# A change to a kernel

A Trainium2 kernel in Tile. Each change is traced through the code before it is run; then its result is given, and at the end why.

## The inputs

The reference program's inputs, by name, type and shape:

~~~text
x: float32 [8, 64, 64, 192]
L0_conv_W_in: float32 [768, 192]
L0_conv_conv_w: float32 [384, 1, 3, 3]
L0_conv_conv_b: float32 [384]
L0_conv_x_proj_weight: float32 [2, 70, 384]
L0_conv_A_logs: float32 [12]
L0_conv_Ds: float32 [12]
L0_conv_dt_bias: float32 [12]
L0_conv_init_states: float32 [12, 64, 32]
L0_conv_W_out: float32 [192, 384]
L0_conv_W1: float32 [768, 192]
L0_conv_b1: float32 [768]
L0_conv_W2: float32 [192, 768]
L0_conv_b2: float32 [192]
L1_conv_bn1_g: float32 [96]
L1_conv_bn1_b: float32 [96]
L1_conv_bn1_m: float32 [96]
L1_conv_bn1_v: float32 [96]
L1_conv_bn2_g: float32 [96]
L1_conv_bn2_b: float32 [96]
L1_conv_bn2_m: float32 [96]
L1_conv_bn2_v: float32 [96]
L1_conv_bn3_g: float32 [96]
L1_conv_bn3_b: float32 [96]
L1_conv_bn3_m: float32 [96]
L1_conv_bn3_v: float32 [96]
L1_conv_conv1_w: float32 [3, 3, 96, 96]
L1_conv_conv1_b: float32 [96]
L1_conv_conv2_w: float32 [3, 3, 96, 96]
L1_conv_conv2_b: float32 [96]
L1_conv_conv3_w: float32 [1, 1, 96, 96]
L1_conv_conv3_b: float32 [96]
L1_conv_ln_g: float32 [96]
L1_conv_ln_b: float32 [96]
L1_conv_in_proj_w: float32 [384, 96]
L1_conv_conv2d_w: float32 [3, 3, 1, 192]
L1_conv_conv2d_b: float32 [192]
L1_conv_x_proj_w: float32 [4, 38, 192]
L1_conv_dt_proj_w: float32 [4, 192, 6]
L1_conv_dt_proj_b: float32 [4, 192]
L1_conv_A_logs: float32 [4, 192, 16]
L1_conv_Ds: float32 [4, 192]
L1_conv_out_norm_g: float32 [192]
L1_conv_out_norm_b: float32 [192]
L1_conv_out_proj_w: float32 [96, 192]
~~~

## The kernel

This version passes the check below. Parts that the changes do not touch are left out, as marked.

~~~python
from contextlib import ExitStack
import concourse.bass as bass
import concourse.tile as tile
from concourse import mybir
from concourse.bass import ds
from concourse.masks import make_identity, make_upper_triangular
from concourse._compat import with_exitstack
F32 = mybir.dt.float32
BF16 = mybir.dt.bfloat16
AF = mybir.ActivationFunctionType
ALU = mybir.AluOpType
PSUM = bass.MemoryType.PSUM
DRAM = bass.MemoryType.DRAM
HH = WW = 64
L = HH * WW
# ... lines 16 to 24 left out
S = 64
Q = 2 * S
NC = L // Q
GC = 8
# ... lines 29 to 31 left out
LC = 1024
# ... lines 33 to 51 left out
class Shared:
    def __init__(self, tc):
        self.tc, self.nc, self.pin = tc, tc.nc, tc.keep_in_program_order
# ... lines 55 to 57 left out
    def one(self, name):
# ... lines 59 to 66 left out
    def pool(self, name, bufs=1):
        return self.tc.tile_pool(name=name, bufs=bufs, side="right")
    def exp_again(self):
        self.pin(self.nc.scalar.preload_act_table_set("natural_log_exp_and_others"))
def setup(cx, cp, dp, p0, p1):
# ... lines 72 to 82 left out
    after = cp.tile([128, 128], F32, tag="after", name="after")
# ... lines 84 to 107 left out
    nc.scalar.activation(k["neg_a0"], k["neg_a0"], AF.Exp)
# ... lines 109 to 140 left out
    nc.scalar.activation(k["neg_a"], k["neg_a"], AF.Exp)
# ... lines 142 to 158 left out
    for n, v in (("eps", 1e-5), ("one", 1.0), ("minus", -1.0)):
        k[n] = cp.tile([128, 1], F32, tag=n, name=n)
        nc.gpsimd.memset(k[n], v)
    for i, bias in (("1", None), ("2", "conv1_b"), ("3", "conv2_b")):
        g, b, m, v = (const(p1[f"bn{i}_{n}"].unsqueeze(1), [CH, 1], f"bn{i}_{n}") for n in "gbmv")
        nc.scalar.activation(v, v, AF.Sqrt, bias=k["eps"][:CH])
        nc.vector.reciprocal(v, v)
        nc.vector.tensor_mul(g, g, v)
        if bias is None:
            nc.vector.tensor_scalar_mul(m, m, -1.0)
        else:
            cb = const(p1[bias].unsqueeze(1), [CH, 1], bias)
# ... lines 171 to 176 left out
    for n, c0, c1 in (("xa", 0, 128), ("xb", 128, DI), ("za", DI, DI + 128), ("zb", DI + 128, 2 * DI)):
        ps = cx.one("ps_b")
# ... lines 179 to 218 left out
def among(gen, calls):
    calls = list(calls)
    for n, cost in enumerate(gen):
# ... lines 222 to 244 left out
def depthwise(cx, pss, diags, pad):
    nc, pin = cx.nc, cx.pin
    for t, (dy, dx) in enumerate(TAPS):
        for i, (ps, diag) in enumerate(zip(pss, diags)):
# ... lines 249 to 258 left out
    cx.pin(cx.nc.sync.dma_start(out=tiles[0], in_=src[0:128]))
    yield None
    for i in range(2):
        cx.pin(cx.nc.sync.dma_start(out=tiles[1][64 * i : 64 * (i + 1)], in_=src[128:C]))
    yield None
def product(cx, outs, weight, cols, xa, xbs):
    nc, pin = cx.nc, cx.pin
    for out, x in zip(outs, xa):
        pin(nc.tensor.matmul(out, lhsT=weight[0][:, cols], rhs=x, start=True, stop=False))
    for b, (out, x) in enumerate(zip(outs, xbs)):
        pin(nc.tensor.matmul(out, lhsT=weight[1][64 * b : 64 * (b + 1), cols], rhs=x, start=False, stop=True))
def conv0(cx, x):
    nc, pin, k = cx.nc, cx.pin, cx.k
    NP, R2 = NB // 2, 2 * RB
    with cx.pool("cw0") as wp, cx.pool("v0", 2) as vp:
        first = [wp.tile([n, WW], F32, tag=f"first{n}", name=f"first{n}") for n in (128, 64)]
        pin(nc.sync.dma_start(out=first[0], in_=x[0:128, 0:WW]))
        pin(nc.sync.dma_start(out=first[1], in_=x[128:C, 0:WW]))
# ... lines 277 to 279 left out
        def load(p):
# ... lines 281 to 285 left out
            for b, n in enumerate((na, nb)):
# ... lines 287 to 294 left out
        def project(p, j):
            pad = pads[j]
            cols = slice(j * 128, (j + 1) * 128)
            if p == 0:
                ps = cx.one("ps_in")
# ... lines 300 to 306 left out
            pss = [cx.one("ps_in") for b in range(2)]
            xa, xb = xts[p]
            product(
                cx, [ps[:, : n * WW] for ps, n in zip(pss, ns)], w_in, cols,
                [xa[:, b * RB * WW : (b * RB + n) * WW] for b, n in enumerate(ns)],
                [xb[64 * b : 64 * (b + 1), : n * WW] for b, n in enumerate(ns)],
            )
            yield 1.8
            for b, n in enumerate(ns):
                rows_in(j, pss[b], n, 2 + b * RB)
            yield 1.8
        def convolve(p, j):
            pss = [cx.one("ps_cv") for i in range(2)]
            yield from depthwise(cx, pss, [diag[0:64, j], diag[64:128, j]], pads[j])
            for i, ps in enumerate(pss):
                xc = xcs[p, 2 * j + i] = vp.tile([128, 512], F32, tag="xc", name="xc", bufs=7)
                pin(nc.scalar.activation(xc, ps, AF.Silu, bias=k["cb"][:, 2 * j + i : 2 * j + i + 1]))
            cx.exp_again()
        def turn(p, q):
            here = slice(q * 128, (q + 1) * 128)
            xo = vp.tile([128, 2, INNER0], F32, tag="xo", name="xo", bufs=3)
            po = vp.tile([128, 2, 2 * NP0], F32, tag="po", name="po")
            for g in range(2):
                ps = cx.one("ps_x")
                for i in range(3):
                    pin(nc.tensor.transpose(ps[:, i * 128 : (i + 1) * 128], xcs[p, 3 * g + i][:, here], k["ident"]))
                pin(nc.scalar.copy(
                    xo[:, :, g * 192 : (g + 1) * 192].rearrange("t b (i c) -> t b i c", i=3),
                    ps[:, : 3 * 128].rearrange("t (i b c) -> t b i c", b=2, c=64),
                ))
                yield 0.6
            pss = [cx.one("ps_p") for b in range(2)]
            for i in range(2 * NJ):
                for b in range(2):
                    side = slice(64 * b, 64 * (b + 1))
                    pin(nc.tensor.matmul(
                        pss[b][:, : 2 * NP0], lhsT=xcs[p, i][side, here], rhs=xp[side, i, :],
                        start=i == 0, stop=i == 2 * NJ - 1,
                    ))
                if i % 3 == 2:
                    yield 1.4
            for b in range(2):
                pin(nc.scalar.copy(po[:, b, :], pss[b][:, : 2 * NP0]))
            yield None
            for rows, t in ((k["xrows"], xo), (k["prows"].rearrange("l k m -> l (k m)"), po)):
                at = p * R2 * WW
                dst = rows[at : at + R2 * WW].rearrange("(b q t) c -> q t b c", b=2, t=128)[q]
                pin(nc.sync.dma_start(out=dst, in_=t))
        w_in = tile_split(wp, "w_in", INNER0)
        yield from load_split(cx, w_in, k["p0_w_in"][:, :INNER0])
        load(0)
        yield None
        pads = [wp.tile([128, R2 + 2, PW], F32, tag=f"pad{j}", name=f"pad{j}") for j in range(NJ)]
        diag = wp.tile([128, NJ, 9, 64], F32, tag="diag", name="diag")
        for j in range(NJ):
            pin(nc.sync.dma_start(out=diag[:, j], in_=k["diag0"][:, j]))
            yield None
        xp = wp.tile([128, 2 * NJ, 2 * NP0], F32, tag="xp0", name="xp0")
        for i in range(2):
            pin(nc.sync.dma_start(
                out=xp[64 * i : 64 * (i + 1)], in_=k["p0_xp"].rearrange("(j p) k m -> p j (k m)", p=64)
            ))
        yield from pause(2)
        for j in range(NJ):
            pin(nc.gpsimd.memset(pads[j], 0.0))
        yield from pause(2)
        load(1)
        yield from pause(2)
        load(1)
        for j in range(NJ):
            yield from project(0, j)
        for p in range(NP):
            for j in range(NJ):
                yield from convolve(p, j)
                if p + 1 < NP and j > 0:
                    yield from project(p + 1, j - 1)
            if p + 1 < NP:
                yield from project(p + 1, NJ - 1)
                if p + 2 < NP:
                    load(p + 2)
            for q in range(4):
                yield from turn(p, q)
def ssd(cx):
    nc, pin, k = cx.nc, cx.pin, cx.k
    K2 = 2 * NH
    chunks = [slice(i * S, (i + 1) * S) for i in range(2)]
    states_of = [slice(d * N0, (d + 1) * N0) for d in range(2)]
    def flat(ap):
        return ap.rearrange("p h c -> p (h c)")
    with cx.pool("g0", 2) as gp, cx.pool("s0", 2) as sp:
        H = sp.tile([2 * N0, NH, HP], F32, tag="H", name="H", bufs=4)
        pin(nc.sync.dma_start(out=H, in_=k["p0_h0"].rearrange("n (h p) -> n h p", p=HP)))
        state = {0: H}
        groups, st = {}, {}
        def group(g):
            both = gp.tile([128, GC, 2, 2, N0], F32, tag="both", name="both")
            raw = gp.tile([128, GC, 2, NH], F32, tag="raw", name="raw")
            for d in range(2):
                for i, (at, dims) in enumerate(token_rows(k["prows"], d, g * GC, GC)):
                    def rows(col, n):
                        return bass.AP(k["prows"].tensor, k["prows"].offset + at + d * NP0 + col, dims + [[1, n]])
                    for bc in range(2):
# ... lines 409 to 434 stand in the diff
            yield
            upto = gp.tile([128, GC * K2], F32, tag="upto", name="upto")
            toend = gp.tile([128, GC * K2], F32, tag="toend", name="toend")
            for out, w in ((upto, k["tri"]), (toend, k["after"])):
                ps = cx.one("ps_u")
                pin(nc.tensor.matmul(ps[:, : GC * K2], lhsT=w, rhs=da, start=True, stop=True))
                pin(nc.scalar.activation(out, ps[:, : GC * K2], AF.Exp))
            over = gp.tile([2 * N0, 2, GC, NH], F32, tag="over", name="over")
            ps = cx.one("ps_o")
            for i in range(2):
                for d in range(2):
                    pin(nc.tensor.matmul(
                        ps[states_of[d], i * GC * NH : (i + 1) * GC * NH], lhsT=k["ones"][:, i, :],
                        rhs=da.rearrange(by_chunk, k=K2)[:, :, d * NH : (d + 1) * NH], start=True, stop=True,
                    ))
            pin(nc.scalar.activation(over.rearrange("p i c h -> p (i c h)"), ps[: 2 * N0, : 2 * GC * NH], AF.Exp))
            yield
            pin(nc.gpsimd.tensor_mul(toend, toend, dt))
            groups[g] = both, over, *(t.rearrange(by_chunk, k=K2) for t in (dt, da, upto, toend))
        coming = group(0)
        for n in (8, 2, 2, 3, 2):
            next(coming)
            yield from pause(n)
        next(coming, None)
        coming = None
        def fetch(c):
            nonlocal coming
            if c % GC == 1 and c // GC + 1 < NC // GC:
                coming = group(c // GC + 1)
            if coming is not None:
                next(coming, None)
            da = groups[c // GC][3]
            R = sp.tile([128, K2, S], F32, tag="R", name="R", bufs=1)
            pin(nc.gpsimd.tensor_mul(R, bcast(k["upto"], 1, K2), bcast(da[:, c % GC, :], 2, S)))
            st[c] = {"R": R}
            yield 0.0
        def decays(c):
            both = groups[c // GC][0]
            X = sp.tile([128, 2, NH, HP], F32, tag="X", name="X")
            pin(nc.sync.dma_start(out=flat(X[:, 0]), in_=k["xrows"][c * Q : (c + 1) * Q]))
            for i, (at, dims) in enumerate(token_rows(k["xrows"], 1, c, 1)):
                src = bass.AP(k["xrows"].tensor, k["xrows"].offset + at, [dims[0], [1, INNER0]])
                pin(nc.sync.dma_start(out=flat(X[chunks[i], 1]), in_=src))
            ps = cx.one("ps_t")
            for i in range(2):
                pin(nc.tensor.transpose(
                    ps[: 2 * N0, i * Q : (i + 1) * Q], both[:, c % GC, i].rearrange("p d n -> p (d n)"), k["ident"]
                ))
            yield 0.6
            bc = sp.tile([2 * N0, 2, Q], F32, tag="bc", name="bc")
            pin(nc.scalar.copy(bc.rearrange("p i t -> p (i t)"), ps[: 2 * N0, : 2 * Q]))
            M = sp.tile([128, 2, NH, S], F32, tag="M", name="M")
            R = st[c].pop("R")
            for d in range(2):
                ps = cx.one("ps_d")[:, : NH * S]
                pin(nc.tensor.matmul(ps, lhsT=k["after"], rhs=flat(R[:, d * NH : (d + 1) * NH, :]), start=True, stop=False))
                pin(nc.tensor.matmul(ps, lhsT=k["ident16"], rhs=flat(k["hide"]), start=False, stop=True))
                if d == 1:
                    pin(nc.scalar.activation(flat(M[:, 0]), ahead, AF.Exp))
                yield 1.0
                ahead = ps
            pin(nc.scalar.activation(flat(M[:, 1]), ahead, AF.Exp))
            st[c].update(X=X, bc=bc, M=M)
        def weigh(c):
            _, over, dt, _, _, toend = groups[c // GC]
            X, bc, M = (st[c][v] for v in ("X", "bc", "M"))
            pss = [cx.one("ps_g")[:, :S] for d in range(2)]
            for i, here in enumerate(chunks):
                for d, nd in enumerate(states_of):
                    pin(nc.tensor.matmul(pss[d][here], lhsT=bc[nd, 0, here], rhs=bc[nd, 1, here], start=True, stop=True))
            heads = "p d h c -> p (d h) c"
            Hm = sp.tile([2 * N0, NH, HP], F32, tag="H", name="Hm", bufs=4)
            pin(nc.gpsimd.tensor_mul(Hm, state[c], bcast(over[:, 0, c % GC, :], 2, HP)))
            xw = sp.tile([128, 2, NH, HP], F32, tag="xw", name="xw", bufs=1)
            pin(nc.gpsimd.tensor_mul(xw.rearrange(heads), X.rearrange(heads), bcast(toend[:, c % GC, :], 2, HP)))
            yield 0.4
            yield None
            for d in range(2):
                pin(nc.vector.tensor_mul(M[:, d], M[:, d], bcast(pss[d], 1, NH)))
            dtx = sp.tile([128, 2, NH, HP], F32, tag="dtx", name="dtx", bufs=1)
            pin(nc.gpsimd.tensor_mul(dtx.rearrange(heads), X.rearrange(heads), bcast(dt[:, c % GC, :], 2, HP)))
            st[c].update(dtx=dtx, xw=xw, Hm=Hm)
        def outputs(c):
            both, over, _, _, upto, _ = groups[c // GC]
            X, bc, M, xw, dtx, Hm = (st[c].pop(v) for v in ("X", "bc", "M", "xw", "dtx", "Hm"))
            pss = [cx.one("ps_s")[: 2 * N0, :INNER0] for i in range(2)]
            for i, here in enumerate(chunks):
                for d, nd in enumerate(states_of):
                    pin(nc.tensor.matmul(
                        pss[i][nd], lhsT=both[here, c % GC, 0, d, :], rhs=flat(xw[here, d]), start=True, stop=True
# ... lines 525 to 527 left out
            ps = pss[0].rearrange("p (h c) -> p h c", c=HP)
            pin(nc.vector.tensor_add(Hm, ps, Hm))
            Hn = sp.tile([2 * N0, NH, HP], F32, tag="H", name="Hn", bufs=4)
            pin(nc.gpsimd.tensor_mul(Hn, Hm, bcast(over[:, 1, c % GC, :], 2, HP)))
# ... lines 532 to 535 left out
            psh = [cx.one("ps_h")[:, :INNER0] for d in range(2)]
            for i, here in enumerate(chunks):
                for d, nd in enumerate(states_of):
                    pin(nc.tensor.matmul(
                        psh[d][here], lhsT=bc[nd, 1, here], rhs=flat((H, Hm)[i][nd]), start=True, stop=True
# ... lines 541 to 543 left out
            ps = pss[1].rearrange("p (h c) -> p h c", c=HP)
            pin(nc.vector.tensor_add(Hn, ps, Hn))
            yo = sp.tile([128, 2, NH, HP], F32, tag="yo", name="yo")
            for d in range(2):
                ps = psh[d].rearrange("p (h c) -> p h c", c=HP)
                pin(nc.vector.tensor_mul(yo[:, d], ps, bcast(upto[:, c % GC, d * NH : (d + 1) * NH], 2, HP)))
            psy = [cx.one("ps_y")[:, :INNER0] for d in range(2)]
            for d in range(2):
                for h in range(NH):
                    for here in chunks:
                        pin(nc.tensor.matmul(
                            psy[d][here, h * HP : (h + 1) * HP], lhsT=M[here, d, h, :], rhs=dtx[here, d, h, :],
                            start=True, stop=d == 1,
                        ))
                    if d == 0:
                        for here in chunks:
                            pin(nc.tensor.matmul(
                                psy[d][here, h * HP : (h + 1) * HP], lhsT=k["skip0"][here, h, :], rhs=X[here, d, h, :],
# ... lines 562 to 568 left out
        def store(c):
# ... lines 570 to 573 left out
            for i, (at, dims) in enumerate(token_rows(y[1], 1, c, 1)):
# ... lines 575 to 578 left out
def mlp0(cx, x, x1):
    nc, pin, k = cx.nc, cx.pin, cx.k
# ... lines 581 to 584 left out
    with cx.pool("mw0") as wp, cx.pool("m0", 2) as mp:
        gT = wp.tile([128, 2, NJ, T], F32, tag="gT", name="gT")
        h1 = wp.tile([128, NF, 2, T], F32, tag="h1", name="h1")
        tiles = (slice(0, 2), slice(2, 3))
        xs, ys, os = {}, {}, {}
        def both(a, b):
            return [a[:, here] for here in blocks], [b[low] for low in lows]
        def loads(i):
            xs[i] = mp.tile([128, 2 * T], F32, tag="xa", name="xa"), mp.tile([128, T], F32, tag="xb", name="xb")
            ys[i] = [[], []]
            def load_x():
                a, b = xs[i]
                pin(nc.sync.dma_start(out=a, in_=x[0:128, i * 2 * T : (i + 1) * 2 * T]))
                for v, low in enumerate(lows):
                    pin(nc.sync.dma_start(out=b[low], in_=x[128:C, (2 * i + v) * T : (2 * i + v + 1) * T]))
            def load_y(v, d):
                t = mp.tile([128, 2, INNER0], F32, tag=f"y{d}", name=f"y{d}", bufs=4 - 2 * d)
# ... lines 602 to 608 left out
        def gate(i):
            for js in tiles:
                pss = [cx.one("ps_z") for b in range(2)]
                n = js.stop - js.start
                for j in range(n):
                    at = slice(j * T, (j + 1) * T)
                    cols = slice((js.start + j) * 128, (js.start + j + 1) * 128)
                    product(cx, [ps[:, at] for ps in pss], w_z, cols, *both(*xs[i]))
                    if j + 1 < n:
                        yield 1.8
                for b, ps in enumerate(pss):
# ... lines 620 to 623 left out
            cx.exp_again()
        def turn(i):
            for b, (y, _) in enumerate(ys.pop(i)):
                pss = []
                for js in tiles:
                    ps = cx.one("ps_t")
# ... lines 630 to 633 left out
                    pss.append(ps)
                yield 1.2
                yield None
                for js, ps in zip(tiles, pss):
                    g = gT[:, b, js, :].rearrange("p j t -> p (j t)")
                    pin(nc.vector.tensor_mul(g, ps[:, : (js.stop - js.start) * T], g))
        def narrow(weight, n, rhs, psa, psb):
# ... lines 641 to 643 left out
            for f in range(n):
                for b, low in enumerate(lows):
# ... lines 646 to 649 left out
        def project(i):
# ... lines 651 to 653 left out
            psa, psb = (cx.one("ps_o") for v in range(2))
# ... lines 655 to 659 left out
        def expand(i):
            for f in range(0, NF, 2):
                pss = [cx.one("ps_h") for b in range(2)]
                for n in range(2):
                    at = slice(n * T, (n + 1) * T)
                    cols = slice((f + n) * 128, (f + n + 1) * 128)
                    product(cx, [ps[:, at] for ps in pss], w1, cols, *both(*os[i]))
                    if n == 0:
                        yield 1.8
                for n in range(2):
                    for b, ps in enumerate(pss):
                        pin(nc.scalar.activation(
                            h1[:, f + n, b, :], ps[:, n * T : (n + 1) * T], AF.Silu, bias=k["b1"][:, f + n : f + n + 1]
                        ))
                if f == NF - 2:
                    cx.exp_again()
                yield 1.8
        def contract(i):
            oa, ob = os.pop(i)
            psa, psb = (cx.one("ps_m") for v in range(2))
# ... lines 680 to 686 left out
            for v, low in enumerate(lows):
                pin(nc.sync.dma_start(out=x1[128:C, (2 * i + v) * T : (2 * i + v + 1) * T], in_=ob[low]))
        w_z, w1 = (tile_split(wp, n, m) for n, m in (("w_z", INNER0), ("w1", HID)))
        w_out = wp.tile([128, NJ, C], F32, tag="w_out", name="w_out")
        w2 = wp.tile([128, NF, C], F32, tag="w2", name="w2")
# ... lines 692 to 695 left out
        pin(nc.sync.dma_start(out=w_out, in_=k["p0_w_out"].rearrange("(j p) m -> p j m", p=128)))
# ... lines 697 to 700 left out
        pin(nc.sync.dma_start(out=w2, in_=k["p0_w2"].rearrange("(f p) m -> p f m", p=128)))
# ... lines 702 to 716 left out
def conv_branch(cx, xl, short, out, side=None):
    nc, pin, k = cx.nc, cx.pin, cx.k
    with cx.pool("cw1") as wp, cx.pool("a1", 2) as ap:
        pads = [[wp.tile([CH, RB + 2, PW], F32, tag=f"p{c}{i}", name=f"p{c}{i}") for i in range(2)] for c in range(2)]
        xs, ys, os, shs, ws = {}, {}, {}, {}, []
        def conv(ps, pad, w):
            for t, (dy, dx) in enumerate(TAPS):
# ... lines 724 to 736 left out
        def scale(r):
# ... lines 738 to 741 left out
            pin(nc.scalar.activation(
                pad[:, lo:hi, 1 : 1 + WW], xs.pop(r)[:, lo:hi, :], AF.Identity, scale=k["s1"], bias=k["t1"]
            ))
            yield 0.0
        def first(r):
            if r + 2 < NB:
                load(r + 2)
            ps = cx.one("ps_c1")[:CH]
# ... lines 750 to 754 left out
            pin(nc.scalar.activation(pad[:, 1 : 1 + RB, 1 : 1 + WW], psv, AF.Relu, scale=k["s2"], bias=k["t2"]))
            if r > 0:
                pin(nc.scalar.activation(above[:, 1 + RB, 1 : 1 + WW], psv[:, 0, :], AF.Relu, scale=k["s2"], bias=k["t2"]))
# ... lines 758 to 761 left out
        def second(r):
            ps = cx.one("ps_c2")[:CH]
            yield from conv(ps, pads[1][r % 2], ws[1])
            ys[r] = ap.tile([CH, 512], F32, tag="y", name="y")
            pin(nc.scalar.activation(ys[r], ps, AF.Relu, scale=k["s3"], bias=k["t3"]))
            yield 1.2
        def third(r):
            ps = cx.one("ps_c3")[:CH]
            pin(nc.tensor.matmul(ps, lhsT=k["conv3_w"], rhs=ys.pop(r), start=True, stop=True))
            os[r] = ap.tile([CH, 512], F32, tag="o", name="o")
            pin(nc.scalar.activation(os[r], ps, AF.Relu, bias=k["conv3_b"]))
# ... lines 773 to 782 left out
        for n in ("conv1_w", "conv2_w"):
            w = wp.tile([CH, 9, CH], F32, tag=n, name=n)
# ... lines 785 to 793 left out
        cx.side = side
        yield from in_turn(range(NB), scale, first, wait, second, third, add, store)
        while cx.aside():
            yield None
def center(cx, sb, xs, means):
    nc, pin = cx.nc, cx.pin
    n = max(x.shape[0] for x in xs)
    ps = cx.one("ps_mean")
    for i, (x, m) in enumerate(zip(xs, means)):
# ... lines 803 to 806 left out
    for i, x in enumerate(xs):
        pin(nc.vector.tensor_sub(x, x, ps[: x.shape[0]]))
    yield None
    for i, x in enumerate(xs):
# ... lines 811 to 814 left out
def normalize(cx, sb, xs, squares, means):
    nc, pin = cx.nc, cx.pin
    n = max(x.shape[0] for x in xs)
    ps = cx.one("ps_var")
    for i, (x, m) in enumerate(zip(squares, means)):
        pin(nc.tensor.matmul(ps[:n], lhsT=m, rhs=x, start=i == 0, stop=i == len(xs) - 1))
    pin(nc.scalar.activation(ps[:n], ps[:n], AF.Ln, bias=cx.k["eps"][:n]))
    pin(nc.scalar.activation(ps[:n], ps[:n], AF.Exp, scale=-0.5))
# ... lines 823 to 826 left out
def scan_inputs(cx, xr, xn, u):
    nc, pin, k = cx.nc, cx.pin, cx.k
    parts = (("a", 0, 128), ("b", 128, DI))
    R2 = 2 * RB
    with cx.pool("dw") as wp, cx.pool("b1", 2) as bp:
        diag, pads = {}, {}
        for n, c0, c1 in parts:
            size = c1 - c0
            pads[n] = [wp.tile([size, R2 + 2, PW], F32, tag=f"p{n}{i}", name=f"p{n}{i}") for i in range(2)]
        xs, us, sqs = {}, {}, {}
        def load(r):
            xs[r] = bp.tile([CH, 512], F32, tag="xt", name="xt", bufs=5)
# ... lines 839 to 845 left out
        def project(r):
            x = xs.pop(r)
            pin(nc.sync.dma_start(out=xn[:, r * 512 : (r + 1) * 512], in_=x))
            for n, c0, c1 in parts:
                size = c1 - c0
                ps = cx.one("ps_in")[:size]
# ... lines 852 to 854 left out
                bias = k["bias_x" + n][:size]
# ... lines 856 to 858 left out
                pin(nc.scalar.activation(pad[:, at : at + RB, 1 : 1 + WW], psv, AF.Identity, bias=bias))
                if r > 0 and r % 2 == 0:
                    pin(nc.scalar.activation(above[:, 1 + R2, 1 : 1 + WW], psv[:, 0, :], AF.Identity, bias=bias))
# ... lines 862 to 865 left out
        def convolve(r):
            n, groups = (("a", (0, 1)), ("b", (2,)))[r % 2]
            pss = [cx.one("ps_cv") for i in groups]
            yield from depthwise(cx, pss, [diag[n][64 * i : 64 * (i + 1)] for i in range(len(groups))], pads[n][r // 2 % 2])
            us[r] = []
            for i, ps in zip(groups, pss):
                o = bp.tile([128, 512], F32, tag="u", name="u", bufs=5)
                pin(nc.scalar.activation(o, ps, AF.Silu, bias=k["dwb"][:, i : i + 1]))
                us[r].append((i, o))
            cx.exp_again()
# ... lines 876 to 884 left out
        for n, c0, c1 in parts:
            diag[n] = wp.tile([c1 - c0, 9, 64], F32, tag="diag" + n, name="diag" + n)
# ... lines 887 to 893 left out
def transposed(cx, u):
    nc, pin = cx.nc, cx.pin
    with cx.pool("t1") as tp:
        wholes = []
        for n, src in enumerate((u[0], u[2][0:64])):
            wholes.append(tp.tile([src.shape[0], L], F32, tag=f"whole{n}", name=f"whole{n}"))
        def load(n, q):
            here = slice(q * L // 4, (q + 1) * L // 4)
            pin(nc.sync.dma_start(out=wholes[n][:, here], in_=(u[0], u[2][0:64])[n][:, here]))
# ... lines 903 to 906 left out
        for whole, dst in zip(wholes, (u[1], u[2][64:128])):
            for q in range(4):
                w0 = q * WW // 4
                part = tp.tile([whole.shape[0], L // 4], F32, tag="part", name="part", bufs=3)
# ... lines 911 to 918 left out
        pin(nc.sync.dma_start(out=front[0][0], in_=front.pop(0)[1]))
def scan_sums(cx, y, u):
    nc, pin, k = cx.nc, cx.pin, cx.k
# ... lines 922 to 927 left out
    with cx.pool("t2") as tp:
# ... lines 929 to 931 left out
        ):
            whole = tp.tile([128, L], F32, tag="whole", name="whole")
            for q in range(4):
                here = cols(q, L // 4)
                pin(nc.sync.dma_start(out=whole[:size, here], in_=seconds[0][:, here]))
                if size < 128:
                    pin(nc.sync.dma_start(out=whole[size:, here], in_=seconds[1][:, here]))
# ... lines 939 to 941 left out
            else:
                others = []
                for q in range(NB + 1):
                    if q < NB:
                        others.append(tp.tile([128, 512], F32, tag="p1", name="p1", bufs=2))
                        pin(nc.sync.dma_start(out=others[q], in_=seconds[1][:, cols(q, 512)]))
                    yield from slots(3 if q == 0 else 1)
                    if q > 0:
                        here = cols(q - 1, 512)
                        pin(nc.gpsimd.tensor_add(whole[:, here], whole[:, here], others[q - 1]))
            def load(r):
                part = tp.tile([128, 512], F32, tag="part", name="part", bufs=3)
                pin(nc.sync.dma_start(out=part[:size], in_=firsts[0][:, cols(r, 512)]))
                vt = tp.tile([size, 512], F32, tag="vt", name="vt", bufs=2)
# ... lines 956 to 959 left out
                p1 = tp.tile([128, 512], F32, tag="p1", name="p1", bufs=2)
# ... lines 961 to 964 left out
            for r in range(NB):
                (part, terms), coming = coming, load(r + 1) if r + 1 < NB else None
                yield from slots(1)
                ps = cx.one("ps_sum")[:size]
                for i, (w, t) in enumerate(terms):
# ... lines 970 to 977 left out
def scan_outputs(cx, y, xn, short, out):
    nc, pin, k = cx.nc, cx.pin, cx.k
    parts = (("a", 0, 128), ("b", 128, DI))
    with cx.pool("e1", 2) as ep:
        st = {}
        def cols(r):
            return slice(r * 512, (r + 1) * 512)
        means = [k["m192"], k["m192"][: DI - 128]]
        def load(r):
            st[r] = {}
            for n, src in (("a", y[0]), ("b", y[2][0:64])):
                v = st[r][n] = ep.tile([src.shape[0], 512], F32, tag="v" + n, name="v" + n, bufs=7)
                pin(nc.sync.dma_start(out=v, in_=src[:, cols(r)]))
            if r == 0:
                yield from pause(6)
            yield 0.0
        def mean(r):
            x = st[r]["xn"] = ep.tile([CH, 512], F32, tag="xn", name="xn", bufs=3)
            pin(nc.sync.dma_start(out=x, in_=xn[:, cols(r)]))
            st[r]["sq"] = yield from center(cx, ep, [st[r]["a"], st[r]["b"]], means)
        def norm(r):
            yield from normalize(cx, ep, [st[r]["a"], st[r]["b"]], st[r].pop("sq"), means)
        def gate(r):
            x = st[r].pop("xn")
            for n in "ab":
                v = st[r][n]
                pin(nc.scalar.activation(v, v, AF.Identity, scale=k["out_norm_g" + n], bias=k["out_norm_b" + n]))
            for n, c0, c1 in parts:
                size = c1 - c0
                ps = cx.one("ps_z")[:size]
                pin(nc.tensor.matmul(ps, lhsT=k["in_proj"][:, DI + c0 : DI + c1], rhs=x, start=True, stop=True))
                z = st[r]["z" + n] = ep.tile([size, 512], F32, tag="z" + n, name="z" + n)
                pin(nc.scalar.activation(z, ps, AF.Silu, bias=k["bias_z" + n][:size]))
                if n == "b":
                    cx.exp_again()
                yield 1.2
            sh = st[r]["sh"] = ep.tile([CH, 512], F32, tag="sh", name="sh", bufs=3)
            pin(nc.sync.dma_start(out=sh, in_=short[:, cols(r)]))
        def apply(r):
            for n in "ab":
                pin(nc.gpsimd.tensor_mul(st[r][n], st[r][n], st[r].pop("z" + n)))
            yield 0.0
        def project(r):
            ps = cx.one("ps_o")[:CH]
            pin(nc.tensor.matmul(ps, lhsT=k["out_a"], rhs=st[r]["a"], start=True, stop=False))
            pin(nc.tensor.matmul(ps, lhsT=k["out_b"], rhs=st[r]["b"], start=False, stop=True))
            yield 2.4
            yield None
            o = st[r]["o"] = ep.tile([CH, 512], F32, tag="o", name="o")
            pin(nc.vector.tensor_add(o, ps, st[r]["sh"]))
        def store(r):
            pin(nc.sync.dma_start(out=out[:, cols(r)], in_=st.pop(r)["o"]))
            yield 0.0
        def ahead(r):
            yield 0.0
        yield from in_turn(range(NB), load, ahead, mean, norm, gate, apply, project, store)
class Beside:
    def __init__(self, cx):
        self.cx, self.stages, self.credit, self.rate, self.costs = cx, [], 0.0, 0.0, {}
    def add(self, gen):
        self.stages.append(gen)
    def spread_over(self, halves, own):
        work = sum(self.costs.get(gen.__name__, 40.0) for gen in self.stages)
        self.rate = own / halves + work / (halves - 13 * len(self.stages))
    def half(self):
        self.cx.aside()
        self.credit = min(self.credit, self.rate) + self.rate
        while self.credit > 0.0 and self.stages:
            for cost in self.stages[0]:
                if cost is None:
                    return
                self.credit -= cost
                if self.credit <= 0.0:
                    return
            self.stages.pop(0)
    def spend(self, cost):
        self.credit -= cost
    def finish(self):
        for gen in self.stages:
            total = sum(cost or 0.0 for cost in gen)
            self.costs.setdefault(gen.__name__, total)
# ... lines 1059 to 1065 stand in the diff
        steps += [(image, 0, s) for s in range(L // LC)] + [(image, 1, s) for s in reversed(range(L // LC))]
    tiles = [(m, t) for m in range(len(steps)) for t in (0, 2, 1)]
    units = [(n, i) for n in range(len(tiles)) for i in range(UN)]
    U = len(units)
    per_image = U // images
    def order(ap, g):
        return reversed_free(ap) if g == 1 else ap
    def repeated(rows, inner):
        n = rows.shape[0]
        row, col = [list(d) for d in rows.ap]
        dims = [row, [0, 128 // n]] if inner else [[0, 128 // n], row]
        return bass.AP(rows.tensor, rows.offset, dims + [col])
    with (
        tc.tile_pool(name="w1", bufs=1) as wp,
        tc.tile_pool(name="n1", bufs=2) as np_,
        tc.tile_pool(name="carry", bufs=2) as cp,
        tc.tile_pool(name="dr1", bufs=2, space=DRAM) as dp,
        tc.tile_pool(name="ps1w", bufs=2, space=PSUM) as pw,
    ):
        u_of, rows_of, bc_of, delta_of, du_of, carries = {}, {}, {}, {}, {}, {}
        dAs, dBs, hs, late = {}, {}, {}, []
        def load(m, t):
            image, g, s = steps[m]
            u = wp.tile([128, LC], F32, tag=f"u{t}", name=f"u{t}")
            pin(nc.sync.dma_start(out=u, in_=us(image)[t][:, s * LC : (s + 1) * LC]))
            u_of.setdefault(m, []).append(u)
        def project(m):
            image, g, s = steps[m]
            if s == (0, L // LC - 1)[g]:
                carries[image, g] = cp.tile([128, 3, UN], F32, tag="carry", name="carry")
                pin(nc.gpsimd.memset(carries[image, g], 0.0))
            rows = wp.tile([NXP, LC], F32, tag="rows", name="rows")
            for here in halves:
                ps = cx.one("ps_xp")
                for t in range(3):
                    pin(nc.tensor.matmul(
                        ps[:NXP], lhsT=k["xp"][:, g, t, :], rhs=u_of[m][t][:, here], start=t == 0, stop=t == 2
                    ))
                    beside.spend(1.2)
                    yield
                pin(nc.scalar.copy(rows[:, here], ps[:NXP]))
            yield
            yield
            bcd = dp.tile([4 * NS, LC], F32, tag="bcd", name="bcd")
            pin(nc.sync.dma_start(out=bcd, in_=rows[0 : 4 * NS]))
            rows_of[m] = rows, bcd
        def lay(m, e, i):
            t = wp.tile([128, LC], F32, tag=f"bc{i}{e}", name=f"bc{i}{e}")
            at = NS * (2 * i + e)
            pin(nc.sync.dma_start(out=t, in_=repeated(rows_of[m][1][at : at + NS], True)))
            bc_of.setdefault((m, e), []).append(t)
        def prepare(n):
            m, t = tiles[n]
# ... lines 1119 to 1166 stand in the diff
                    at = 32 * (2 * odd + half)
                    for v in range(3):
                        pin(nc.sync.dma_start(
                            out=dus[at + UD * v : at + UD * (v + 1)],
# ... lines 1171 to 1177 stand in the diff
            dAs[q] = np_.tile([128, LC], F32, tag="dA", name="dA", bufs=AHEAD + 1)
            pin(nc.sync.dma_start(out=dAs[q], in_=repeated(delta_of[n][UD * i : UD * (i + 1)], False)))
        def decay(q):
            n, i = units[q]
            m, t = tiles[n]
            pin(nc.scalar.activation(dAs[q], dAs[q], AF.Exp, scale=k["neg_a"][:, steps[m][1], t, i : i + 1]))
        def spread(q):
            n, i = units[q]
            dBs[q] = pw.tile([128, 2, 512], F32, tag="w", name="dB")
            for half in range(2):
                at = 32 * (2 * (i % 2) + half)
                pin(nc.tensor.matmul(
                    dBs[q][:, half, :], lhsT=k["spread"][at : at + 3 * UD, :], rhs=du_of[n][at : at + 3 * UD, i // 2, :],
                    start=True, stop=True,
                ))
        def of(q):
            n, i = units[q]
            m, t = tiles[n]
            image, g, _ = steps[m]
            return *bc_of[m, (i // 8 if t == 2 else t)], carries[image, g][:, t, i : i + 1], 0 if g == 1 else LC - 1, g
        def weigh(q):
            dBs[q] = dBs[q].rearrange("p a b -> p (a b)")
            pin(nc.vector.tensor_mul(dBs[q], dBs[q], of(q)[0]))
        def scan(q):
            _, C_, carry, last, g = of(q)
            dA, dB = dAs.pop(q), dBs.pop(q)
            h = hs[q] = np_.tile([128, LC], F32, tag="h", name="h", bufs=4 + BEHIND + 1)
            pin(nc.vector.tensor_tensor_scan(order(h, g), order(dA, g), order(dB, g), carry, ALU.mult, ALU.add))
            rest = slice(1, LC) if last == 0 else slice(0, LC - 1)
            pin(nc.gpsimd.tensor_mul(h[:, rest], h[:, rest], C_[:, rest]))
        def carry_on(q):
            _, C_, carry, last, _ = of(q)
            end = hs[q][:, last : last + 1]
            pin(nc.scalar.copy(carry, end))
            pin(nc.scalar.activation(end, end, AF.Identity, scale=C_[:, last : last + 1]))
        def gather(q):
            n, i = units[q]
            m, t = tiles[n]
            image, g, s = steps[m]
            y = np_.tile([128, LC], F32, tag="y", name="y")
            for here in halves:
                ps = cx.one("acc")
                for v in range(4):
                    pin(nc.tensor.matmul(
                        ps[32 * v : 32 * (v + 1)], lhsT=k["gather"], rhs=hs[q - 3 + v][:, here], start=True, stop=True
                    ))
                beside.spend(1.6)
                yield
                pin(nc.scalar.copy(y[:, here], ps))
            for v in range(4):
                del hs[q - 3 + v]
            late.append((ys(image)[g][t][UD * (i - 3) : UD * (i + 1), s * LC : (s + 1) * LC], y))
        def store():
            rows, y = late.pop()
            for v in range(4):
                pin(nc.sync.dma_start(out=rows[UD * v : UD * (v + 1)], in_=y[32 * v : 32 * v + UD]))
        cx.exp_again()
        for t in range(3):
            load(0, t)
        for _ in project(0):
            pass
        for i in range(2):
            lay(0, 0, i)
        for _ in prepare(0):
            pass
        for q in range(AHEAD):
            fetch(q)
        for q in range(2):
            decay(q)
        spread(0)
        coming, due, following, gathering = None, 0, None, iter(())
        for q in range(U + BEHIND):
            n, at = divmod(q, UN)
            if q < U:
                m, t = tiles[n]
                if q == 0 or q == U - per_image + 2 * BEHIND:
                    start_image(q // per_image, 2 * (per_image - 24))
                if at == 0:
                    coming, due = prepare(n + 1) if n + 1 < len(tiles) else None, 0
                if at in (4, 5):
# ... lines 1258 to 1272 left out
                if q + AHEAD < U:
                    fetch(q + AHEAD)
# ... lines 1275 to 1277 left out
            if (q - BEHIND) % 4 == 3 and q > BEHIND:
                gathering = gather(q - BEHIND)
            if (q - BEHIND) % 4 == 1 and q > BEHIND + 1:
# ... lines 1281 to 1303 left out
def vision_mamba_pair_kernel(ctx: ExitStack, tc: tile.TileContext, x: bass.AP, p0: dict, p1: dict, out: bass.AP):
    B = x.shape[0]
    cx = Shared(tc)
    cp = ctx.enter_context(tc.tile_pool(name="c", bufs=1))
    dp = ctx.enter_context(tc.tile_pool(name="d", bufs=1, space=DRAM))
    d2 = ctx.enter_context(tc.tile_pool(name="d2", bufs=2, space=DRAM))
    x1 = dp.tile([B, C, L], F32, tag="x1", name="x1")
    cx.singles = [ctx.enter_context(tc.tile_pool(name="ps", bufs=4, space=PSUM))]
# ... lines 1312 to 1338 left out
    with tc.tile_pool(name="ps_a", bufs=4, space=PSUM) as more:
# ... lines 1340 to 1348 left out
    def start_image(b, halves):
        stages(b + 1)
        beside.spread_over(halves, 450.0)
# ... lines 1352 to 1403 left out
def kernel(**inputs):
# ... lines 1405 to 1421 left out
    p0, p1 = ({n: dram(f"in_{i}_{n}_dram", a) for n, a in d.items()} for i, d in enumerate(layers))
# ... lines 1423 to 1428 left out
~~~

## The check

Each version is built for the chip and then run in the instruction-level simulator with its race detector on. The run must end, and the outputs must be finite and agree with the reference within bounds. A version can fail by a data race, a semaphore race, a deadlock, NaN or inf, wrong values, a read of memory that it has not written, or a refusal by the build. The simulator fills memory that was never written with NaN and refuses most reads of bytes that still belong to an earlier tile. Tile gives a tile its slot at its first write; tiles of one tag take their slots in the order in which the code first writes them, while other ready work may be reordered; a deadlock over slots is found when the kernel is built.

## Change 1, to the kernel above

~~~diff
--- before.py
+++ after.py
@@ -409,26 +409,16 @@
                         pin(nc.sync.dma_start(out=both[chunks[i], :, bc, d, :], in_=rows(bc * N0, N0)))
                     pin(nc.sync.dma_start(out=raw[chunks[i], :, d, :], in_=rows(2 * N0, NH)))
             yield
-            dt, ta, tb, tc, da = (
-                gp.tile([128, GC * K2], F32, tag=n, name=n, bufs=2 if n[0] == "d" else 1)
-                for n in ("dt", "ta", "tb", "tc", "da")
-            )
+            dt, da = (gp.tile([128, GC * K2], F32, tag=n, name=n) for n in ("dt", "da"))
             by_chunk = "p (c k) -> p c k"
             pin(nc.gpsimd.tensor_add(
                 dt.rearrange("p (c d h) -> p c d h", d=2, h=NH), raw,
                 bcast(k["dtb0"].rearrange("p (d h) -> p d h", d=2), 1, GC),
             ))
             yield
-            pin(nc.scalar.activation(ta, dt, AF.Abs))
-            pin(nc.scalar.activation(ta, ta, AF.Exp, scale=-1.0))
-            pin(nc.scalar.activation(tb, ta, AF.Identity, bias=k["one"]))
-            pin(nc.scalar.activation(tc, tb, AF.Ln))
-            pin(nc.scalar.activation(tb, tb, AF.Identity, bias=k["minus"]))
-            pin(nc.scalar.activation(dt, dt, AF.Relu))
+            pin(nc.scalar.activation(dt, dt, AF.Softplus))
+            cx.exp_again()
             yield
-            pin(nc.gpsimd.tensor_sub(tb, tb, ta))
-            pin(nc.gpsimd.tensor_sub(tc, tc, tb))
-            pin(nc.gpsimd.tensor_add(dt, dt, tc))
             pin(nc.gpsimd.tensor_mul(
                 da.rearrange(by_chunk, k=K2), dt.rearrange(by_chunk, k=K2), bcast(k["neg_a0"], 1, GC)
             ))
@@ -1059,7 +1049,7 @@
         self.stages = []
 def selective_scan(cx, us, ys, beside, images, start_image, tail):
     nc, tc, pin, k = cx.nc, cx.tc, cx.pin, cx.k
-    AHEAD, BEHIND = 4, 2
+    AHEAD, BEHIND = 6, 2
     halves = [slice(q * 512, (q + 1) * 512) for q in range(LC // 512)]
     steps = []
     for image in range(images):
@@ -1119,48 +1109,35 @@
             image, g, s = steps[m]
             rows = rows_of[m][0]
             bias = k["dtb"][:, g, t : t + 1]
-            dl, e, w, b = (wp.tile([128, LC], F32, tag=v, name=v) for v in ("dl", "e", "w", "b"))
+            dl, du = (wp.tile([128, LC], F32, tag=v, name=v) for v in ("dl", "du"))
             pss = [cx.one("ps_dt") for here in halves]
             for ps, at, here in zip(pss, DTS, halves):
                 took = slice(at, at + 2 * RK)
                 pin(nc.tensor.matmul(ps, lhsT=k["dtw"][took, g, t, :], rhs=rows[took, here], start=True, stop=True))
             beside.spend(1.2)
-            for i, (ps, here) in enumerate(zip(pss, halves)):
-                yield 1 + i
-                pin(nc.scalar.activation(e[:, here], ps, AF.Abs, bias=bias))
-                pin(nc.scalar.activation(dl[:, here], ps, AF.Relu, bias=bias))
+            yield 1
+            for ps, here in zip(pss, halves):
+                pin(nc.scalar.activation(dl[:, here], ps, AF.Softplus, bias=bias))
+            cx.exp_again()
             yield 3
-            pin(nc.scalar.activation(e, e, AF.Exp, scale=-1.0))
-            pin(nc.scalar.activation(w, e, AF.Identity, bias=k["one"]))
-            yield 4
-            pin(nc.scalar.activation(b, w, AF.Ln))
-            pin(nc.scalar.activation(w, w, AF.Identity, bias=k["minus"]))
-            yield 5
-            pin(nc.gpsimd.tensor_sub(w, w, e))
+            pin(nc.gpsimd.tensor_mul(du, dl, u_of[m][t]))
             yield 6
-            pin(nc.gpsimd.tensor_sub(b, b, w))
-            yield 8
-            pin(nc.gpsimd.tensor_add(dl, dl, b))
-            yield 10
-            du = wp.tile([128, LC], F32, tag="e", name="du")
-            pin(nc.gpsimd.tensor_mul(du, dl, u_of[m][t]))
-            yield 12
             dld = dp.tile([128, LC], F32, tag="dld", name="dld")
             pin(nc.sync.dma_start(out=dld, in_=dl))
             delta_of[n] = dld
-            yield 13
+            yield 7
             terms = wp.tile([128, 3, LC], BF16, tag="terms", name="terms")
             pin(nc.scalar.copy(terms[:, 0, :], du))
-            yield 15
+            yield 9
             pin(nc.gpsimd.tensor_sub(du, du, terms[:, 0, :]))
-            yield 16
+            yield 11
             pin(nc.scalar.copy(terms[:, 1, :], du))
-            yield 18
+            yield 13
             pin(nc.gpsimd.tensor_sub(terms[:, 2, :], du, terms[:, 1, :]))
-            yield 21
+            yield 17
             dud = dp.tile([3, 128, LC], BF16, tag="dud", name="dud")
             pin(nc.sync.dma_start(out=dud.rearrange("s p l -> p s l"), in_=terms))
-            yield 24
+            yield 21
             dus = np_.tile([128, UN // 2, 512], BF16, tag="dus", name="dus")
             for half in range(2):
                 for odd in range(2):
@@ -1171,7 +1148,7 @@
                             in_=dud[v].rearrange("(i odd c) l -> odd c i l", odd=2, c=UD)[odd][:, :, halves[half]],
                         ))
                 if half == 0:
-                    yield 26
+                    yield 23
             du_of[n] = dus
         def fetch(q):
             n, i = units[q]
~~~

### Trace

1. The hunks, in order.
- `group`, allocation: tags `ta`, `tb`, `tc` go; `dt` and `da` take the `bufs=2` of pool `g0`.
- `group`, arithmetic: six ScalarE activations and three GpSimd ops become `activation(dt, dt, AF.Softplus)` in place, then `cx.exp_again()`.
- `selective_scan`: `AHEAD` goes from 4 to 6, touching tag `dA` (`bufs=AHEAD + 1`), the prologue and the index in `fetch(q + AHEAD)`.
- `prepare`, allocation: tags `e`, `w`, `b` go; `du` gets its own tag, `[128, LC]` F32.
- `prepare`, arithmetic: one `AF.Softplus` per half from the `ps_dt` PSUM tiles into `dl`, then `cx.exp_again()`.
- `prepare`, yields: renumbered to 1, 3, 6, 7, 9, 11, 13, 17, 21, 23; this moves the tracing of `dld`, `terms`, `dud`, `dus`.

2. `dt`, `da` slots. Before, `bufs=2 if n[0] == "d" else 1` gave both 2; `cx.pool("g0", 2)` gives both 2 now. The yields of `group` stay in number and place, so `for n in (8, 2, 2, 3, 2): next(coming)` drives it as before.

3. Does Softplus replace the same function? With e = exp(-|x|), the old code formed relu(x) + ln(1+e) − ((1+e) − 1 − e). The last bracket only corrects the rounding of 1+e, so the value is softplus(x). In `prepare` the bias enters as `bias=bias` on both old reads of `ps` and on the new one. The formula agrees.

4. Is the new operand legal, and how exact is it? ScalarE reads SBUF and PSUM, and `dl[:, here]` is F32 in SBUF. The Trainium skill, "ScalarE: Activation LUTs", lists function names ending in an ellipsis and does not name Softplus or its error budget. It states that tables are not fp32-exact, and that a function absent from the active set gives a wrong smooth result unless the compiler back end places a load first. The diff follows each Softplus with `cx.exp_again()`, as after each `AF.Silu`. The removed correction term shows that the old code cared for small values of softplus. Whether the builder accepts `AF.Softplus`, and whether its accuracy holds, is not settled by any printed line; both stay open.

5. Writes before reads. `dt` is written whole by `nc.gpsimd.tensor_add(dt..., raw, ...)` before the in-place activation. `dl` is written in columns 0:512 and 512:1024 by the loop over `zip(pss, halves)`, before `tensor_mul(du, dl, u_of[m][t])` and the DMA into `dld`. `du` is first written by that `tensor_mul`, whole. Its single slot is last read by `tensor_sub(terms[:, 2, :], du, terms[:, 1, :])`, which precedes the next `prepare`. The removed ops carried only Tile's own waits; the remaining edges ScalarE → GpSimd on `dt` and `dl` are read-after-write on a tile.

6. PSUM. The two `ps_dt` tiles are each read once, both after `yield 1`, instead of twice at yields 1 and 2. They are held for a shorter stretch, so pressure on the shared banks falls.

7. Space. A `[128, 1024]` F32 tile is 4 KiB per partition. Pool `w1` loses `e`, `w`, `b` and gains `du`: −8 KiB. Tag `dA` goes from 5 to 7 slots: +8 KiB. The net is zero.

8. What is `UN`? `dus` is filled at `32 * (2 * odd + half) + UD * v` for three `v`, `dud[v]` splits 128 rows as `(i odd c)` with `c=UD`, and `dus` has `UN // 2` for `i`; so UN·UD = 128. `du_of[n][at : at + 3 * UD]` must fit 32 partitions, so UD ≤ 10, and UD divides 128 with an even quotient: UD ≤ 8, UN ≥ 16. `i // 8 if t == 2` selects among layouts `e`, which with `4 * NS` rows and `at = NS * (2 * i + e)` are two; that gives UN = 16, UD = 8.

9. A count that disagrees: the yields of the passing code reach 26, above UN = 16. So a yield is not an iteration number `at`. `start_image(q // per_image, 2 * (per_image - 24))` passes twice a unit count as `halves`, and `Beside.half` is the step; the yields fit half-iterations, 0 to 31 per tile, half `2 * at` and `2 * at + 1`. The lines that compare `due` (1281 to 1303) are left out.

10. Does `fetch(q + 6)` find `delta_of`? `prepare(n + 1)` starts at `at == 0` of tile n. The first fetch of tile n+1 happens when at + AHEAD = 16: `at = 12` before, `at = 10` now. `delta_of[n] = dld` follows `yield 6` now (before: `yield 12`), which is about `at = 3`. In the old code the write fell at `at = 6`, six iterations ahead of the fetch; now it is seven ahead. Even read as whole iterations, 6 precedes 10. For q = 0, `prepare(0)` is run to its end before `fetch(0..5)`, all of tile 0. At the end, `q + AHEAD < U` stops at unit U−1.

11. `dA` slots. The prologue writes units 0 to 5 into six of seven slots. In trip q, unit q+6 is fetched while units q to q+5 may be live: seven tiles for seven slots. Before it was q to q+4, five for five. Trip 0 takes the seventh slot; trip 1 fetches unit 7 and needs the slot of unit 0, whose last reader is `tensor_tensor_scan(..., order(dA, g), ...)` in `scan(0)`. The distance from fetch to the freeing scan is AHEAD+1 units in both versions, so the freeing scan sits at the same place in program order relative to the fetch that waits on it. No cycle arises from this count.

12. `dld`, pool `dr1` with `bufs=2`. In tile n, `dld(n+1)` is written at about `at = 3`. The last read of `dld(n−1)` is the fetch of unit 15 of tile n−1, traced at `at = 9` of that tile. That is long before.

13. `u_of[m][t]`, single slot per tag `u0..u2`. The read in `tensor_mul(du, ...)` moves earlier, from yield 10 to yield 3. All three `u` of step m are loaded before `project(m)`, which `prepare` already needs at its head through `rows_of[m]`. The next load into the tag only gains from an earlier release.

14. `dus`, two slots. It is now first written after `yield 21`, about `at = 10`, not 12. `dus(n+1)` takes the slot of `dus(n−1)`, last read by `spread` of tile n−1, finished before tile n starts; `dus(n)` keeps the other slot. `du_of[n + 1]` is set after yield 23 rather than 26, earlier than the `spread` that needs it. `dud` and `terms` are read within the same `prepare`.

15. Weighing. Slots, space, indices and write-before-read all close on printed lines: `bufs=AHEAD + 1` for `dA`, and `delta_of[n] = dld` after `yield 6` for the riskiest new access, the earlier fetch. No certain fault was found. The open point is `AF.Softplus`: a refusal at build would come first if the function were unsupported, and a tolerance miss would follow if its table were coarse for small values. Neither follows from a printed line, so the forecast is a pass, with real doubt.

Verdict before the run: it passes the check (chance of passing: 57 in 100).

### Result

The version passed the check. It also gave the right result on a Trainium2 chip.

## Why change 1 passed

A near version read memory that it had not written, or went out of bounds:

~~~text
RuntimeError: Attempt to read data for sbuf tensor e_6488 (id: 602) accessed memory that's uninitialized
~~~

From that version to this one (the hunks that bear on the fault; 4 others are left out):

~~~diff
--- before.py
+++ after.py
@@ -1120,5 +1110,5 @@
             rows = rows_of[m][0]
             bias = k["dtb"][:, g, t : t + 1]
-            dl, e, w, b = (wp.tile([128, LC], F32, tag=v, name=v) for v in ("dl", "e", "w", "b"))
+            dl, du = (wp.tile([128, LC], F32, tag=v, name=v) for v in ("dl", "du"))
             pss = [cx.one("ps_dt") for here in halves]
             for ps, at, here in zip(pss, DTS, halves):
@@ -1126,39 +1116,27 @@
                 pin(nc.tensor.matmul(ps, lhsT=k["dtw"][took, g, t, :], rhs=rows[took, here], start=True, stop=True))
             beside.spend(1.2)
-            for i, (ps, here) in enumerate(zip(pss, halves)):
-                yield 1 + i
+            yield 1
+            for ps, here in zip(pss, halves):
                 pin(nc.scalar.activation(dl[:, here], ps, AF.Softplus, bias=bias))
+            cx.exp_again()
             yield 3
-            pin(nc.scalar.activation(e, e, AF.Exp, scale=-1.0))
-            pin(nc.scalar.activation(w, e, AF.Identity, bias=k["one"]))
-            yield 4
-            pin(nc.scalar.activation(b, w, AF.Ln))
-            pin(nc.scalar.activation(w, w, AF.Identity, bias=k["minus"]))
-            yield 5
-            pin(nc.gpsimd.tensor_sub(w, w, e))
+            pin(nc.gpsimd.tensor_mul(du, dl, u_of[m][t]))
             yield 6
-            pin(nc.gpsimd.tensor_sub(b, b, w))
-            yield 8
-            pin(nc.gpsimd.tensor_add(dl, dl, b))
-            yield 10
-            du = wp.tile([128, LC], F32, tag="e", name="du")
-            pin(nc.gpsimd.tensor_mul(du, dl, u_of[m][t]))
-            yield 12
             dld = dp.tile([128, LC], F32, tag="dld", name="dld")
             pin(nc.sync.dma_start(out=dld, in_=dl))
             delta_of[n] = dld
-            yield 13
+            yield 7
             terms = wp.tile([128, 3, LC], BF16, tag="terms", name="terms")
             pin(nc.scalar.copy(terms[:, 0, :], du))
-            yield 15
+            yield 9
             pin(nc.gpsimd.tensor_sub(du, du, terms[:, 0, :]))
-            yield 16
+            yield 11
             pin(nc.scalar.copy(terms[:, 1, :], du))
-            yield 18
+            yield 13
             pin(nc.gpsimd.tensor_sub(terms[:, 2, :], du, terms[:, 1, :]))
-            yield 21
+            yield 17
             dud = dp.tile([3, 128, LC], BF16, tag="dud", name="dud")
             pin(nc.sync.dma_start(out=dud.rearrange("s p l -> p s l"), in_=terms))
-            yield 24
+            yield 21
             dus = np_.tile([128, UN // 2, 512], BF16, tag="dus", name="dus")
             for half in range(2):
~~~

The most exposed place is `prepare`, where a chain of scratch tiles is cut out. In the original kernel `activation(e[:, here], ps, AF.Abs, bias=bias)` wrote both halves of `e` before `activation(e, e, AF.Exp, scale=-1.0)` read it.

The near version put `AF.Softplus` into `dl` in place of the `Abs` and `Relu` lines but kept `e`, `w`, `b` and their chain. No line writes `e` there before the in-place `Exp`, which is its first reader in the code. The message names the tensor, `e_6488`, as uninitialized, but no instruction; the `Exp` is likely the reader. `du` shared tag `"e"` there, under the name `du`, and is written later.

This version removes the writer and every reader together. `dl, du = (wp.tile(...) for v in ("dl", "du"))` allocates only what is used. The loop over `zip(pss, halves)` writes columns 0:512 and 512:1024 of `dl` before `tensor_mul(du, dl, u_of[m][t])` and the DMA into `dld`. That `tensor_mul` writes `du` whole before `nc.scalar.copy(terms[:, 0, :], du)` reads it.

The deciding rule comes from the check and the message: a tile is written, under its own name, before its first read. The chip run confirms this version; no chip run of the near version is shown.

The trace in hindsight. Step 5 decided it: `dl` and `du` are written whole before their first read. Step 15 named the earlier fetch as riskiest; the near run failed instead on the scratch chain that it kept after dropping the writer of `e`.

Step 4 is false in "as after each `AF.Silu`": `expand` calls `cx.exp_again()` only `if f == NF - 2`, and `gate` in `scan_outputs` only `if n == "b"`.

The counts hold: −8 KiB against +8 KiB, UN = 16, seven `dA` slots, first fetch at `at = 10`. Step 7's net of zero covers only pools `w1` and `n1`; it leaves out pool `g0`, which also loses the single-slot tags `ta`, `tb` and `tc`.

Step 9 guessed half-iterations; steps 10 to 12 and 14 rested on that guess or on the left-out loop body.

The result settles step 4's doubts: `AF.Softplus` builds, and is within bounds on these inputs, on the chip too.

To carry over. When one activation replaces a chain of ops through scratch tiles, list each tile whose writer is removed and confirm that no line still reads it, in-place ops such as `activation(e, e, ...)` included. Then confirm that the slices written into each remaining tile cover what each read takes of it, before that read.
